# A change to a kernel

A Trainium2 kernel in raw Bass. Each change is traced through the code before it is run; then its result is given, and at the end why.

## The inputs

From the reference program:

~~~python
kernel_name = 'mk_flamingo_gated_d2_seqx_r8_2d81a1'
~~~

The reference program's inputs, by name, type and shape:

~~~text
x: float32 [8, 256, 128]
ctx_1024: float32 [8, 256, 128]
fside_BxS2_0: float32 [8, 256]
mask_BxS2_bk0: bool [8, 256]
g_xattn: float32 [2]
g_ffn: float32 [2]
L0_xattn_Wq: float32 [128, 128]
L0_xattn_bq: float32 [128]
L0_xattn_Wk: float32 [128, 128]
L0_xattn_bk: float32 [128]
L0_xattn_Wv: float32 [128, 128]
L0_xattn_bv: float32 [128]
L0_xattn_Wo: float32 [128, 128]
L0_xattn_bo: float32 [128]
L0_ffn_weight: float32 [128, 128]
L0_ffn_bias: float32 [128]
L1_xattn_Wq_w: float32 [128, 128]
L1_xattn_Wq_b: float32 [128]
L1_xattn_Wkv_w: float32 [256, 128]
L1_xattn_Wkv_b: float32 [256]
L1_xattn_out_w: float32 [128, 128]
L1_xattn_out_b: float32 [128]
L1_ffn_Wr: float32 [8, 128]
L1_ffn_br: float32 [8]
L1_ffn_W1: float32 [8, 512, 128]
L1_ffn_b1: float32 [8, 512]
L1_ffn_W2: float32 [8, 128, 512]
L1_ffn_b2: float32 [8, 128]
L1_ffn_gamma: float32 [128]
L1_ffn_beta: float32 [128]
~~~

## The kernel

This version passes the check below. Parts that the changes do not touch are left out, as marked.

~~~python
import numpy as np
import concourse.bass as bass
from concourse import mybir
from contextlib import ExitStack
F32 = mybir.dt.float32
F32R = mybir.dt.float32r
I32 = mybir.dt.int32
U32 = mybir.dt.uint32
U8 = mybir.dt.uint8
ALU = mybir.AluOpType
ACT = mybir.ActivationFunctionType
AX = mybir.AxisListType.X
B, S, D, H, E, F = 8, 256, 128, 16, 8, 512
HD = D // H
NB = D // 32
FB = F // 128
SCALE = HD ** -0.5
FAR = 1e30
EPS = 1e-5
ROW_MAX, ROW_BIAS = 24, 25
def columns(widths):
    at, n = {}, 0
    for name, w in widths:
        at[name] = (n, n + w)
        n += w
    return at, n
CONST_AT, NCONST = columns([("ident", 128), ("qaux", 1), ("kaux", 1), ("iota", E), ("b1", E * FB), ("b2", E), ("bq", 2),
                            ("bk", 2), ("gates", 4), ("bv", 2 * 128), ("ffn_b", 128), ("gamma", 128), ("beta", 128),
                            ("br", E)])
SEL_AT, NSEL = columns([("sel", 4 * 4 * 128), ("auxsel", 128), ("eye", 128), ("causal", 64), ("wsel", E * 128)])
def program(nc, x, ctx_in, side_col, mask_col, side_row, mask_row, const, selectors, w_attn, w_ffn, w_router, w1, w2, out):
    stack = ExitStack()
    with stack:
        def sb(name, shape, dt=F32):
            return stack.enter_context(nc.sbuf_tensor(name, shape, dt))
        def sem(name):
            return stack.enter_context(nc.semaphore(name))
        cst = sb("cst", [128, NCONST])
        rnd = sb("rnd", [128, NSEL], F32R)
        def c(name):
            a, b = CONST_AT[name]
            return cst[:, a:b]
        def cr(name):
            a, b = SEL_AT[name]
            return rnd[:, a:b]
# ... lines 46 to 51 left out
        wdT = sb("wdT", [128, 128])
# ... lines 53 to 56 left out
        gate = sb("gate", [128, 4])
# ... lines 58 to 77 left out
        x2 = sb("x2", [128, 2, D])
# ... lines 79 to 82 left out
        def two(name, shape, dt=F32):
            return [sb(f"{name}{l}", shape, dt) for l in range(2)]
# ... lines 85 to 96 left out
        P = sb("P", [128, 2, 4, 4, S])
# ... lines 98 to 112 left out
        xd = sb("xd", [128, 2 * NB, 32])
        xdT = sb("xdT", [128, S])
# ... lines 115 to 144 left out
        SC = stack.enter_context(nc.psum_tensor("SC", [128, 4, 512], F32))
        PV = stack.enter_context(nc.psum_tensor("PV", [128, 512], F32))
        HP = stack.enter_context(nc.psum_tensor("HP", [128, 2, 512], F32))
        OP = stack.enter_context(nc.psum_tensor("OP", [128, 512], F32))
        names = """apart const_in sel_in bias_rows bias_row_in attn0_w_in attn1_w_in ffn_w_in router_w_in w1_in w1_split w2_in side_in x_in ctx_in_ xres_sb rounded ones_set
            gates_done prep_step pool_prep wd_quant wdT_ps wdT_sb batch_bias
            lnx_stats lnx_veps lnx_rstd lnf_stats lnf_veps lnf_rstd lny_stats lny_veps lny_rstd lnz_stats lnz_veps lnz_rstd
            xf_sb x3n_sb ctxT_ps ctx0_sb ctx1_sb p_masked pvs_sb x1_sb x2_sb x3_sb x1b_sb xd_sb xdT_ps xdT_sb ffn_ps
            next_step attn0_step attn1_step x3T_ps x3T_sb x3h_sb x3l_sb xb3_sb logits_ps gap_sb egap_sb weights_sb wT_ps wT_sb wbc_ps wbc_sb
            h_ps relu_sb o_ps te_sb acc_sb zT_ps z_stats z_veps z_rstd zn_sb zg_sb out_sb stored moe_step""".split()
        s = {n: sem(n) for n in names}
        for n in """xn_sb k_ps v_ps xnT_ps xnT_sb q_ps k_hi q_hi k_lo q_lo v_sb kstack_ps qstack_ps kstack_sb qstack_sb
                s_ps s_max mxT_ps mneg_sb max_row st_ps exp_sb pv_ps on_sb y_ps""".split():
            s[n] = [sem(f"{n}{l}") for l in range(2)]
        NEXT_STEPS, ATTN0_STEPS, ATTN1_STEPS, MOE_STEPS = 2, 18, 4, 14
        S0_STEPS = ((), (), (0, 2), (4, 5), (6,), (7,), (8,), (9,))
        MID_STEPS = ((10,), (11,), (12,), (), (13, 14))
        X_STEPS = ((15,), (16,), (17,), (18,), (19,), (20,), (21,), (22,), (23,))
        A1_STEPS = ((24,), (26,), (), (), (), (), (25,), (27,))
        TAIL_STEPS = ((28,), (), (30,), (), (29,), (), (31,), (33,), (35,))
        PROJECT_AT, PROJECT_STEP = 4, 23
        def pair_of(n, other):
            return n % 2 if other is None else 0
        def first_of(b):
            return isinstance(b, int) and b == 0
        def counted(eng, semaphore, base):
            n = [0]
            def done(ins):
                n[0] += 1
                return ins.then_inc(semaphore, 1)
            def settle(apart=False):
                (wait_apart(eng, semaphore, base + n[0]) if apart else eng.wait_ge(semaphore, base + n[0]))
            return done, settle, n
        def wait_apart(eng, semaphore, value):
            eng.wait_ge(semaphore, value)
            if not isinstance(value, int):
                eng.sem_inc(s["apart"])
        def per_block(t, nb):
            return t[:, 0:nb].unsqueeze(2).to_broadcast([128, nb, 32])
        def fp6_scale(dve, done, settle, src, nb):
            v = slice(0, nb)
            done(dve.tensor_reduce(bmax[:, v], src, AX, ALU.max, apply_absolute_value=True))
            settle()
            done(dve.tensor_scalar(scl[:, v], bmax[:, v], 1.0 / 7.5, 1e-30, ALU.mult, ALU.max))
            settle()
            done(dve.reciprocal(rscl[:, v], scl[:, v]))
            settle()
            done(dve.tensor_tensor(yq[:, v], src, per_block(rscl, nb), ALU.mult))
        def fp6_round(dve, done, settle, nb, dst, last):
            v = slice(0, nb)
            settle()
            done(dve.tensor_scalar(eb[:, v], yq[:, v].bitcast(I32), 0x7F800000, None, ALU.bitwise_and))
            settle()
            done(dve.tensor_scalar(eb[:, v].bitcast(F32), eb[:, v].bitcast(F32), 1.0, 4.0, ALU.max, ALU.min))
            settle()
            done(dve.tensor_scalar(ib[:, v], eb[:, v], -1.0, float(257 << 23), ALU.mult, ALU.add))
            done(dve.tensor_tensor(ps_[:, v], eb[:, v].bitcast(F32), per_block(scl, nb), ALU.mult))
            settle()
            done(dve.tensor_tensor(yq[:, v], yq[:, v], ib[:, v].bitcast(F32), ALU.mult))
            settle()
            done(dve.tensor_scalar(rq[:, v], yq[:, v], 12582912.0, -12582912.0, ALU.add, ALU.add))
            settle()
            done(dve.tensor_tensor(yq[:, v], rq[:, v], yq[:, v], ALU.subtract))
            settle()
            done(dve.scalar_tensor_tensor(yq[:, v], yq[:, v], 0.5, rq[:, v], ALU.is_ge, ALU.subtract))
            settle()
            dve.scalar_tensor_tensor(dst, yq[:, v], -0.125, ps_[:, v], ALU.mult, ALU.mult).then_inc(last, 1)
        def q_range(l, kt):
            return (0, S) if l == 1 else ((0, 192), (128, 256))[kt]
        def unit(n):
            return n // 4, (n // 2) % 2, n % 2
        def flat(t):
            return t[:].rearrange("p q d -> p (q d)")
        def stages(enter, body, loop):
            enter(0)
            body(0, None, None, 1)
            body(1, 0, None, 2)
            with loop(0, B - 3) as m:
                body(m + 2, m + 1, m, m + 3)
            body(B - 1, B - 2, B - 3, None)
            body(None, B - 1, B - 2, None)
            body(None, None, B - 1, None)
        block = stack.enter_context(nc.Block())
        @block.sync
        def _(sp):
            def load(b):
                sp.dma_start(xin[:], x[:, bass.ds(b, 1)].rearrange("p o q d -> p (o q) d")).then_inc(s["x_in"], 16)
                sp.dma_start(cin[:], ctx_in[:, bass.ds(b, 1)].rearrange("p o q d -> p (o q) d")).then_inc(s["ctx_in_"], 16)
            def max_rows(b, l):
                sp.wait_ge(s["mneg_sb"][l], b + 1)
                for i in range(4):
                    r = 32 * i + ROW_MAX
                    sp.dma_start(qs[l][r:r + 1, :, :].bitcast(F32),
                                 mneg[l][4 * i:4 * i + 4, :].bitcast(F32)).then_inc(s["max_row"][l], 16)
            def store(m):
                wait_apart(sp, s["out_sb"], m + 2)
                sp.dma_start(out[:, bass.ds(m, 1)].rearrange("p o q d -> p (o q) d"), outt[:]).then_inc(s["stored"], 16)
            def body(b0, b1, m, nxt):
                if nxt is not None:
                    sp.wait_ge(s["ctxT_ps"], b0 + 1)
                    sp.wait_ge(s["xn_sb"][0], b0 + 1)
                    wait_apart(sp, s["xres_sb"], b0 + 1)
                    load(nxt)
                if b0 is not None:
                    max_rows(b0, 0)
                if b1 is not None:
                    max_rows(b1, 1)
                if m is not None:
                    store(m)
# ... lines 254 to 262 left out
            sp.dma_start(wrT[:], w_router).then_inc(s["router_w_in"], 16)
            for half in range(2):
                n = E * FB // 2
                sp.dma_start(w1_raw[half].rearrange("p (n m) -> p n m", m=128),
                             w1[:, n * half:n * half + n]).then_inc(s["w1_in"], 16)
            sp.dma_start(w2s[:], w2).then_inc(s["w2_in"], 16)
            sp.wait_ge(s["bias_rows"], 1)
# ... lines 270 to 273 left out
        def _(pe):
            def transpose2(dst, src):
                for t in range(2):
                    last = pe.transpose(dst[:, t * 128:(t + 1) * 128], src[:, t * 128:(t + 1) * 128], ident)
                return last
            def keys_values(b, l):
                pe.matmul(SC[:, 3, 0:S], wat[:, l, 1], ctxT[l][:], start=True, stop=True).then_inc(s["k_ps"][l], 1)
                for t in range(2):
                    last = pe.matmul(SC[:, 1, t * 128:(t + 1) * 128], ctxT[l][:, t * 128:(t + 1) * 128], wat[:, l, 2],
                                     start=True, stop=True)
                last.then_inc(s["v_ps"][l], 1)
            def turn_ctx(b):
                pe.wait_ge(s["ctx_in_"], 16 * b + 16)
                transpose2(SC[:, 1], flat(cin)).then_inc(s["ctxT_ps"], 1)
            def turn_x(b, l):
                pe.wait_ge(s["xn_sb"][l], b + 1)
                transpose2(SC[:, 0], flat(xn[l])).then_inc(s["xnT_ps"][l], 1)
            def queries(b, l):
                pe.wait_ge(s["xnT_sb"][l], b + 1)
                pe.matmul(SC[:, 2, 0:S], wat[:, l, 0], xnT[:], start=True, stop=True).then_inc(s["q_ps"][l], 1)
            def stack_keys(b, l, x2_of):
                if first_of(b) and l == 0:
                    pe.wait_ge(s["rounded"], 1)
                pe.wait_ge(s["k_lo"][l], b + 1)
                if l == 1:
                    pe.wait_ge(s["batch_bias"], 2 * b + 2)
                for half, bank in ((0, 3), (1, 0)):
                    if half == 1 and x2_of is not None:
                        pe.wait_ge(s["x2_sb"], x2_of + 1)
                    for tt in range(2):
                        o = SC[:, bank, tt * S:(tt + 1) * S]
                        t = 2 * half + tt
                        pe.matmul(o, sel[:, 2, t], kh[:], start=True, stop=False)
                        last = pe.matmul(o, sel[:, 3, t], kl[:], start=False, stop=l == 0)
                        if l == 1:
                            last = pe.matmul(o, cr("auxsel")[0:1, :], kbrow[:], start=False, stop=True)
                    last.then_inc(s["kstack_ps"][l], 1)
            def stack_queries(b, l):
                pe.wait_ge(s["q_lo"][l], b + 1)
                pe.wait_ge(s["v_sb"][l], 2 * b + 2)
                for half, bank in ((0, 2), (1, 1)):
                    for tt in range(2):
                        o = SC[:, bank, tt * S:(tt + 1) * S]
                        t = 2 * half + tt
                        pe.matmul(o, sel[:, 0, t], qh[:], start=True, stop=False)
                        last = pe.matmul(o, sel[:, 1, t], ql[:], start=False, stop=True)
                    last.then_inc(s["qstack_ps"][l], 1)
            def score_unit(b, l, n, pair, single=False):
                if n == 0:
                    pe.wait_ge(s["kstack_sb"][l], 2 * b + 2)
                    pe.wait_ge(s["qstack_sb"][l], 2 * b + 2)
                qt, tp, u = unit(n)
                if single and n >= 1:
                    pe.wait_ge(s["s_max"][l], 8 * b + n)
                elif n >= 2:
                    pe.wait_ge(s["s_max"][l], 8 * b + n - 1)
                nk = 128 if l == 0 and qt == 0 else S
                masked = l == 0 and qt == 1
                for tt in range(2):
                    for i in (2 * u, 2 * u + 1):
                        r = slice(32 * i, 32 * i + 32)
                        last = pe.matmul(SC[:, 2 * pair + i % 2, tt * S:tt * S + nk], qs[l][r, 2 * tp + tt, qt * 128:qt * 128 + 128],
                                         ks[l][r, 2 * tp + tt, 0:nk], start=True, stop=not masked, skip_group_check=masked)
                if masked:
                    for i in (2 * pair, 2 * pair + 1):
                        last = pe.matmul(SC[:, i].rearrange("p (t k) -> p t k", t=2)[:, :, 128:192], cr("eye"),
                                         cr("causal").unsqueeze(1).to_broadcast([128, 2, 64]),
                                         start=False, stop=True, skip_group_check=True)
                last.then_inc(s["s_ps"][l], 1)
            def max_out(b, l):
                pe.wait_ge(s["s_max"][l], 8 * b + 8)
                dst = PV if l == 0 else SC[:, 0]
                for qt in range(2):
                    last = pe.transpose(dst[0:H, qt * 128:qt * 128 + 128], mx[l][:, qt].rearrange("p i t -> p (i t)"), ident)
                last.then_inc(s["mxT_ps"][l], 1)
            def attend_unit(b, l, n, pair, single=False):
                if n == 0:
                    pe.wait_ge(s["max_row"][l], 64 * b + 64)
                tp, kt, u = unit(n)
                if single and n >= 1:
                    pe.wait_ge(s["exp_sb"][l], 8 * b + n)
                elif n >= 2:
                    pe.wait_ge(s["exp_sb"][l], 8 * b + n - 1)
                a, z = q_range(l, kt)
                for tt in range(2):
                    for i in (2 * u, 2 * u + 1):
                        r = slice(32 * i, 32 * i + 32)
                        last = pe.matmul(SC[:, 2 * pair + i % 2, tt * S:tt * S + z - a], ks[l][r, 2 * tp + tt, kt * 128:kt * 128 + 128],
                                         qs[l][r, 2 * tp + tt, a:z], start=True, stop=True)
                last.then_inc(s["st_ps"][l], 1)
            def weigh(b, l, n):
# ... lines 365 to 370 left out
                for tt in range(2):
                    for ii in range(2):
                        i, t, j = 2 * u + ii, 2 * tp + tt, 2 * ii + tt
                        for a, z in parts:
                            last = pe.matmul(PV[32 * j:32 * j + 32, tp * S + a:tp * S + z], vst[l][:, kt, 4 * i + t],
                                             P[:, kt, 2 * tp + u, 2 * ii + tt, a:z], start=(kt == 0 and u == 0),
                                             stop=(kt == 1 and u == 1), skip_group_check=True)
                if n == 7:
                    last.then_inc(s["pv_ps"][l], 1)
            def project(b, l, dst):
                pe.wait_ge(s["on_sb"][l], b + 1)
                for qt in range(2):
                    for ab in range(2):
                        last = pe.matmul(dst[:, qt * 128:qt * 128 + 128], on[l][:, ab, qt * 128:qt * 128 + 128],
                                         wat[:, l, 3 + ab], start=(ab == 0), stop=(ab == 1))
                last.then_inc(s["y_ps"][l], 1)
            def ffn_turn(b):
                pe.wait_ge(s["xd_sb"], b + 1)
                transpose2(SC[:, 0], xd[:].rearrange("p n k -> p (n k)")).then_inc(s["xdT_ps"], 1)
            def ffn_out(b):
                pe.wait_ge(s["xdT_sb"], b + 1)
                for qt in range(2):
                    last = pe.matmul(SC[:, 0, qt * 128:qt * 128 + 128], xdT[:, qt * 128:qt * 128 + 128], wdT[:],
                                     start=True, stop=True)
                last.then_inc(s["ffn_ps"], 1)
            def moe_in(m):
                pe.wait_ge(s["x3n_sb"], m + 1)
                transpose2(HP[:, 0], flat(x3n)).then_inc(s["x3T_ps"], 1)
            def logits(m):
                pe.wait_ge(s["x3T_sb"], m + 1)
                for qt in range(2):
                    last = pe.matmul(PV[:, qt * E:qt * E + E], x3T[:, qt * 128:qt * 128 + 128], wrT[:],
                                     start=True, stop=True)
                last.then_inc(s["logits_ps"], 1)
            def moe_weights(m, g):
                if g == 0:
                    pe.wait_ge(s["weights_sb"], m + 1)
                    for qt in range(2):
                        last = pe.transpose(PV[0:2 * E, qt * 128:qt * 128 + 128], wc[:, qt].bitcast(F32), ident)
                    last.then_inc(s["wT_ps"], 1)
                    pe.wait_ge(s["wT_sb"], m + 1)
                else:
                    pe.wait_ge(s["wbc_sb"], 4 * m + g)
                for e in (2 * g, 2 * g + 1):
                    last = pe.matmul(PV[:, (e % 2) * S:(e % 2) * S + S], wsel[0:2 * E, e], wT[:], start=True, stop=True)
                last.then_inc(s["wbc_ps"], 1)
            def step(m, g, b0):
# ... lines 418 to 429 left out
                if g % 2 == 1 and e >= 1:
                    if p == 0 and e >= 2:
                        pe.wait_ge(s["te_sb"], E * m + e - 1)
                    if e == 1 and p == 0:
                        pe.wait_ge(s["zn_sb"], m + 1)
                    if g == PROJECT_STEP + 2 and b0 is not None:
                        pe.wait_ge(s["x1_sb"], b0 + 1)
                    pe.wait_ge(s["relu_sb"], 4 * E * m + 4 * (e - 1) + 2 * p + 2)
                    for k in (2 * p, 2 * p + 1):
                        last = pe.matmul(OP[:, 0:S], w2s[:, FB * (e - 1) + k], hbuf[:, (e - 1) % 2, k],
                                         start=(k == 0), stop=(k == FB - 1))
                    if p == 1:
                        last.then_inc(s["o_ps"], 1)
            def moe_out(m):
                pe.wait_ge(s["acc_sb"], E * m + E)
                transpose2(OP, acc[:]).then_inc(s["zT_ps"], 1)
            def enter(b):
                turn_ctx(b)
                pe.wait_ge(s["ctx0_sb"], b + 1)
                keys_values(b, 0)
                turn_x(b, 0)
                queries(b, 0)
                stack_keys(b, 0, None)
                stack_queries(b, 0)
                for n in range(2):
                    score_unit(b, 0, n, n % 2)
            def body(b0, b1, m, nxt):
                def steps(gs):
                    for g in gs if m is not None else ():
                        step(m, g, b0)
                for n in range(8):
                    if b0 is not None and n >= 2:
                        score_unit(b0, 0, n, n % 2)
                    if m is not None:
                        if n == 0:
# ... lines 465 to 470 left out
                if b0 is not None:
                    if m is not None:
                        pe.wait_ge(s["wbc_sb"], 4 * m + 4)
                    max_out(b0, 0)
                if b1 is not None:
                    pe.wait_ge(s["ctx1_sb"], b1 + 1)
                    keys_values(b1, 1)
                    turn_x(b1, 1)
                steps(MID_STEPS[0])
                if b1 is not None:
                    queries(b1, 1)
                steps(MID_STEPS[1])
                if b1 is not None:
                    stack_keys(b1, 1, None)
                steps(MID_STEPS[2])
                if b1 is not None:
                    stack_queries(b1, 1)
                steps(MID_STEPS[3])
                if b1 is not None:
                    score_unit(b1, 1, 0, 0)
                steps(MID_STEPS[4])
                if b1 is not None:
                    score_unit(b1, 1, 1, pair_of(1, b0), single=b0 is not None)
                for n in range(8):
                    if b0 is not None:
                        attend_unit(b0, 0, n, 1 - pair_of(n, b1), single=b1 is not None)
                    steps(X_STEPS[n])
                    if b1 is not None and n < 6:
                        score_unit(b1, 1, n + 2, pair_of(n, b0), single=b0 is not None)
                    if b1 is not None and n == 6:
                        max_out(b1, 1)
                    if b0 is not None and n >= 1:
                        if n == 1:
                            pe.wait_ge(s["mneg_sb"][0], b0 + 1)
                        weigh(b0, 0, n - 1)
                steps(X_STEPS[8])
                if b0 is not None:
                    weigh(b0, 0, 7)
                for n in range(8):
                    if b1 is not None:
                        if n == 1 and b0 is not None:
                            pe.wait_ge(s["exp_sb"][0], 8 * b0 + 8)
                        attend_unit(b1, 1, n, n % 2)
                    if b1 is not None and n >= 2:
                        if n == 2 and b0 is not None:
                            pe.wait_ge(s["pvs_sb"], b0 + 1)
                        weigh(b1, 1, n - 2)
                    if n == PROJECT_AT and b0 is not None:
                        if m is not None:
                            pe.wait_ge(s["te_sb"], E * m + (PROJECT_STEP + 1) // 4 - 1)
                        project(b0, 0, OP[:, S:2 * S])
                    steps(A1_STEPS[n])
                if b1 is not None:
                    weigh(b1, 1, 6)
                if nxt is not None:
                    turn_ctx(nxt)
                steps(TAIL_STEPS[0])
                if b1 is not None:
                    weigh(b1, 1, 7)
                steps(TAIL_STEPS[1])
                if first_of(b0):
                    pe.wait_ge(s["wd_quant"], 1)
                    pe.transpose(SC[:, 3, 0:128], wdq[:], ident).then_inc(s["wdT_ps"], 1)
                    pe.wait_ge(s["wdT_sb"], 1)
                if nxt is not None:
                    pe.wait_ge(s["ctx0_sb"], nxt + 1)
                    keys_values(nxt, 0)
                steps(TAIL_STEPS[2])
                if nxt is not None:
                    turn_x(nxt, 0)
                steps(TAIL_STEPS[3])
                if nxt is not None:
                    queries(nxt, 0)
                if b0 is not None:
                    ffn_turn(b0)
                steps(TAIL_STEPS[4])
                if b0 is not None:
                    ffn_out(b0)
                steps(TAIL_STEPS[5])
                if b1 is not None:
                    project(b1, 1, PV[:, 0:S])
                steps(TAIL_STEPS[6])
                if nxt is not None:
                    stack_keys(nxt, 0, b0)
                steps(TAIL_STEPS[7])
                if nxt is not None:
                    stack_queries(nxt, 0)
                steps(TAIL_STEPS[8])
                for n in range(2):
                    if nxt is not None:
                        score_unit(nxt, 0, n, n % 2)
                if m is not None:
                    moe_out(m)
                if first_of(b0):
                    pe.wait_ge(s["attn1_w_in"], 16)
                    pe.wait_ge(s["router_w_in"], 16)
# ... lines 567 to 572 left out
        def _(act):
            def ctx_keep(b, b1):
                if b1 is not None:
                    act.wait_ge(s["v_ps"][1], b1 + 1)
                act.activation(ctxT[1][:], ctxT[0][:], ACT.Copy).then_inc(s["ctx1_sb"], 1)
            def ctx_turned(b):
                act.wait_ge(s["ctxT_ps"], b + 1)
                if not first_of(b):
                    act.wait_ge(s["ctx1_sb"], b)
                act.activation(ctxT[0][:], SC[:, 1, 0:S], ACT.Copy).then_inc(s["ctx0_sb"], 1)
            def keys(b, l):
                act.wait_ge(s["k_ps"][l], b + 1)
                act.activation(kh[:], SC[:, 3, 0:S], ACT.Identity, bias=c("bk")[:, l:l + 1]).then_inc(s["k_hi"][l], 1)
            def x_turned(b, l):
                act.wait_ge(s["xnT_ps"][l], b + 1)
                act.activation(xnT[:], SC[:, 0, 0:S], ACT.Copy).then_inc(s["xnT_sb"][l], 1)
            def queries(b, l):
                act.wait_ge(s["q_ps"][l], b + 1)
                act.activation(qh[:], SC[:, 2, 0:S], ACT.Identity, bias=c("bq")[:, l:l + 1]).then_inc(s["q_hi"][l], 1)
            def stacks(b, l):
                for half, bank in ((0, 3), (1, 0)):
                    act.wait_ge(s["kstack_ps"][l], 2 * b + half + 1)
                    act.activation(ks[l][:, 2 * half:2 * half + 2].rearrange("p t k -> p (t k)"), SC[:, bank],
                                   ACT.Identity, bias=c("kaux")).then_inc(s["kstack_sb"][l], 1)
                for half, bank in ((0, 2), (1, 1)) if l == 0 else ():
                    act.wait_ge(s["qstack_ps"][0], 2 * b + half + 1)
                    act.activation(qs[0][:, 2 * half:2 * half + 2].rearrange("p t q -> p (t q)"), SC[:, bank],
                                   ACT.Identity, bias=c("qaux")).then_inc(s["qstack_sb"][0], 1)
            def max_out(b, l):
                act.wait_ge(s["mxT_ps"][l], b + 1)
                act.activation(mneg[l][:], (PV if l == 0 else SC[:, 0])[0:H, 0:S], ACT.Copy, scale=-1.0).then_inc(s["mneg_sb"][l], 1)
            def exp_unit(b, l, n, pair):
                tp, kt, u = unit(n)
                a, z = q_range(l, kt)
                act.wait_ge(s["st_ps"][l], 8 * b + n + 1)
                scores = SC[:, 2 * pair:2 * pair + 2].rearrange("p i (t q) -> p i t q", t=2)[:, :, :, 0:z - a]
                more = {"bias": ebias[:, kt:kt + 1]} if l == 1 else {}
                act.activation(P[:, kt, 2 * tp + u, :, a:z].rearrange("p (i t) q -> p i t q", i=2), scores, ACT.Exp,
                               scale=SCALE, **more).then_inc(s["exp_sb"][l], 1)
            def step(m, g):
                e, p = g // 4, (g % 4) // 2
                if g % 2 == 0 and e < E:
                    act.wait_ge(s["h_ps"], 2 * E * m + 2 * e + p + 1)
                    if e >= 2 and p == 0:
                        act.wait_ge(s["o_ps"], E * m + e - 1)
                    for k in range(2):
                        f = 2 * p + k
                        act.activation(hbuf[:, e % 2, f], HP[:, p, k * S:(k + 1) * S], ACT.Relu,
                                       bias=c("b1")[:, FB * e + f:FB * e + f + 1]).then_inc(s["relu_sb"], 1)
            def enter(b):
                ctx_turned(b)
                keys(b, 0)
                x_turned(b, 0)
                queries(b, 0)
                stacks(b, 0)
            def body(b0, b1, m, nxt):
                def steps(gs):
                    for g in gs if m is not None else ():
                        step(m, g)
                if b0 is not None:
# ... lines 633 to 635 left out
                for n in range(8):
                    if m is not None:
# ... lines 638 to 644 left out
                        if n == 4:
                            act.wait_ge(s["wT_ps"], m + 1)
                            act.activation(wT[:], PV[0:2 * E, 0:S], ACT.Copy).then_inc(s["wT_sb"], 1)
                        if n >= 4:
                            g = n - 4
                            act.wait_ge(s["wbc_ps"], 4 * m + g + 1)
                            act.activation(wbc[:, 2 * g:2 * g + 2].rearrange("p e q -> p (e q)"), PV[:],
                                           ACT.Copy).then_inc(s["wbc_sb"], 1)
                    steps(S0_STEPS[n])
                if b0 is not None:
                    max_out(b0, 0)
                if b1 is not None:
                    keys(b1, 1)
                    x_turned(b1, 1)
                steps(MID_STEPS[0])
                if b1 is not None:
                    queries(b1, 1)
                steps(MID_STEPS[1])
                if b1 is not None:
                    stacks(b1, 1)
                for gs in MID_STEPS[2:]:
                    steps(gs)
                if b0 is not None:
                    ctx_keep(b0, b1)
                for n in range(8):
                    if b0 is not None:
                        exp_unit(b0, 0, n, 1 - pair_of(n, b1))
                    steps(X_STEPS[n])
                    if b1 is not None and n == 6:
                        max_out(b1, 1)
                steps(X_STEPS[8])
                if b0 is not None:
                    act.wait_ge(s["pv_ps"][0], b0 + 1)
                    act.activation(pvs[:], PV[:], ACT.Copy).then_inc(s["pvs_sb"], 1)
                for n in range(8):
                    if b1 is not None:
                        exp_unit(b1, 1, n, n % 2)
                    steps(A1_STEPS[n])
                if nxt is not None:
                    ctx_turned(nxt)
                steps(TAIL_STEPS[0])
                steps(TAIL_STEPS[1])
                if first_of(b0):
                    act.wait_ge(s["wdT_ps"], 1)
                    act.activation(wdT[:], SC[:, 3, 0:128], ACT.Copy).then_inc(s["wdT_sb"], 1)
                if nxt is not None:
                    keys(nxt, 0)
                steps(TAIL_STEPS[2])
                if nxt is not None:
                    x_turned(nxt, 0)
                steps(TAIL_STEPS[3])
                if nxt is not None:
                    queries(nxt, 0)
                if b0 is not None:
                    act.wait_ge(s["xdT_ps"], b0 + 1)
                    act.activation(xdT[:], SC[:, 0, 0:S], ACT.Copy).then_inc(s["xdT_sb"], 1)
                for gs in TAIL_STEPS[4:8]:
                    steps(gs)
                if nxt is not None:
                    stacks(nxt, 0)
                steps(TAIL_STEPS[8])
            act.wait_ge(s["const_in"], 16)
            act.activation(gate[:], c("gates"), ACT.Tanh).then_inc(s["gates_done"], 1)
            stages(enter, body, act.Fori)
        @block.vector
        def _(dve):
            def spread(src, name, done, settle):
                for qt in range(2):
                    done(dve.bn_stats(stats[name][:, qt], src[:, qt]))
                settle(apart=True)
                for qt in range(2):
                    last = dve.bn_aggr(mv[name][:, qt], stats[name][:, qt])
                last.then_inc(s[name + "_stats"], 1)
            def center(src, b, name, dst, dst_sem):
                dve.wait_ge(s[name + "_rstd"], b + 1)
                for qt in range(2):
                    last = dve.tensor_scalar(dst[:, qt], src[:, qt], mv[name][:, qt, 0:1], rstd[name][:, qt:qt + 1],
                                             ALU.subtract, ALU.mult)
                last.then_inc(dst_sem, 1)
            def batch_bias(b):
                if not first_of(b):
                    dve.wait_ge(s["exp_sb"][1], 8 * b)
                dve.tensor_copy(ebias[:], ebc[:, bass.ds(b, 1)].rearrange("p o k -> p (o k)")).then_inc(s["batch_bias"], 1)
                dve.tensor_copy(kbrow[:], kbr[:, bass.ds(b * S, S)].bitcast(F32)).then_inc(s["batch_bias"], 1)
            def keys_values(b, l):
                dve.wait_ge(s["k_hi"][l], b + 1)
                dve.scalar_tensor_tensor(kl[:], SC[:, 3, 0:S], c("bk")[:, l:l + 1], kh[:].bitcast(F32),
                                         ALU.add, ALU.subtract).then_inc(s["k_lo"][l], 1)
                dve.wait_ge(s["v_ps"][l], b + 1)
                if first_of(b):
                    dve.wait_ge(s["ones_set"], 4)
                for slot in range(2):
                    hs = slice(8 * slot, 8 * slot + 8)
                    dve.tensor_tensor(
                        vst[l][:, :, hs, 8 * slot:8 * slot + 8],
                        SC[:, 1, 0:S].rearrange("p (k h d) -> p k h d", k=2, d=HD)[:, :, hs],
                        c("bv")[:, 128 * l:128 * l + 128].rearrange("p (o h d) -> p o h d", o=1, d=HD)[:, :, hs].to_broadcast([128, 2, 8, HD]),
                        ALU.add).then_inc(s["v_sb"][l], 1)
            def queries(b, l):
                dve.wait_ge(s["q_hi"][l], b + 1)
                dve.scalar_tensor_tensor(ql[:], SC[:, 2, 0:S], c("bq")[:, l:l + 1], qh[:].bitcast(F32),
                                         ALU.add, ALU.subtract).then_inc(s["q_lo"][l], 1)
            def stacks(b, l):
                for half, bank in ((0, 2), (1, 1)):
                    dve.wait_ge(s["qstack_ps"][l], 2 * b + half + 1)
                    dve.tensor_scalar(qs[l][:, 2 * half:2 * half + 2].rearrange("p t q -> p (t q)"), SC[:, bank],
                                      c("qaux"), None, ALU.add).then_inc(s["qstack_sb"][l], 1)
# ... lines 752 to 765 left out
            def sums(src, done, settle):
                done(dve.stream_shuffle(sh[:], src[:], [16 + r % 16 for r in range(32)]))
                settle()
                done(dve.reciprocal(rsh[:], sh[:]))
            def normalize(l, src, settle):
                settle()
                dve.tensor_tensor(on[l][:].rearrange("p a q -> p (a q)"), src[:], rsh[:], ALU.mult).then_inc(s["on_sb"][l], 1)
            def router(m, done, settle):
                dve.wait_ge(s["logits_ps"], m + 1)
# ... lines 775 to 803 left out
            def step(m, g):
                if g % 4 == 3 and g >= 7:
                    e = g // 4 - 1
                    if e % 2 == 0:
                        dve.wait_ge(s["wbc_sb"], 4 * m + e // 2 + 1)
                    dve.wait_ge(s["o_ps"], E * m + e + 1)
                    if e >= 2:
                        dve.wait_ge(s["acc_sb"], E * m + e - 1)
                    dve.scalar_tensor_tensor(te[:, e % 2], OP[:, 0:S], c("b2")[:, e:e + 1], wbc[:, e],
                                             ALU.add, ALU.mult).then_inc(s["te_sb"], 1)
            def moe_spread(m, done, settle):
                dve.wait_ge(s["zT_ps"], m + 1)
                for qt in range(2):
                    done(dve.bn_stats(zst[:, qt], OP[:, qt * 128:qt * 128 + 128]))
                settle(apart=True)
                for qt in range(2):
                    last = dve.bn_aggr(zmv[:, qt], zst[:, qt])
                last.then_inc(s["z_stats"], 1)
            def moe_center(m):
                dve.wait_ge(s["z_rstd"], m + 1)
                for qt in range(2):
                    last = dve.tensor_scalar(zn[:, qt], OP[:, qt * 128:qt * 128 + 128], zmv[:, qt, 0:1], zrs[:, qt:qt + 1],
                                             ALU.subtract, ALU.mult)
                last.then_inc(s["zn_sb"], 1)
            def enter(b):
                done, settle, _ = counted(dve, s["next_step"], NEXT_STEPS * b)
                dve.wait_ge(s["x_in"], 16 * b + 16)
                spread(xin, "lnx", done, settle)
                center(xin, b, "lnx", xn[0], s["xn_sb"][0])
                keys_values(b, 0)
                queries(b, 0)
                dve.wait_ge(s["sel_in"], 16)
                dve.tensor_copy(rnd[:], sel_raw).then_inc(s["rounded"], 1)
                for n in range(2):
                    max_unit(b, 0, n, n % 2)
            def body(b0, b1, m, nxt):
                def steps(gs):
                    for g in gs if m is not None else ():
                        step(m, g)
# ... lines 843 to 862 left out
                if b1 is not None:
                    queries(b1, 1)
                steps(MID_STEPS[1])
                steps(MID_STEPS[2])
                if b1 is not None:
                    stacks(b1, 1)
                steps(MID_STEPS[3])
                if first_of(b0):
                    dve.wait_ge(s["w1_in"], 32)
                    for half in range(2):
                        n = E * FB // 2
                        hi, lo = (t[:, n * half:n * half + n].rearrange("p n m -> p (n m)") for t in (w1h, w1l))
                        dve.tensor_copy(hi, w1_raw[half]).then_inc(s["w1_split"], 1)
                        dve.wait_ge(s["w1_split"], 2 * half + 1)
                        dve.tensor_tensor(lo, w1_raw[half], hi.bitcast(F32), ALU.subtract).then_inc(s["w1_split"], 1)
                if b1 is not None:
                    max_unit(b1, 1, 0, 0)
                steps(MID_STEPS[4])
                if b1 is not None:
                    max_unit(b1, 1, 1, pair_of(1, b0))
                for n in range(8):
# ... lines 884 to 888 left out
                    if nxt is not None and n == 5:
                        center(xin, nxt, "lnx", xn[0], s["xn_sb"][0])
                    steps(X_STEPS[n])
                steps(X_STEPS[8])
                for n in range(8):
                    if n == 0 and b0 is not None:
                        wait_apart(dve, s["pvs_sb"], b0 + 1)
                        sums(pvs, a_done, a_settle)
                        normalize(0, pvs, a_settle)
                    if n == PROJECT_AT and b0 is not None:
                        dve.wait_ge(s["y_ps"][0], b0 + 1)
                        dve.scalar_tensor_tensor(x1[:], OP[:, S:2 * S].rearrange("p (q d) -> p q d", q=2), gate[:, 0:1],
                                                 xres[:], ALU.mult, ALU.add).then_inc(s["x1_sb"], 1)
                        dve.wait_ge(s["x1_sb"], b0 + 1)
                        spread(x1, "lnf", a_done, a_settle)
                        center(x1, b0, "lnf", xf, s["xf_sb"])
                        dve.wait_ge(s["xf_sb"], b0 + 1)
                        fp6_scale(dve, a_done, a_settle, xf[:].rearrange("p q (n k) -> p (q n) k", k=32), 2 * NB)
                    steps(A1_STEPS[n])
                if b0 is not None:
                    fp6_round(dve, a_done, a_settle, 2 * NB, xd[:], s["xd_sb"])
                steps(TAIL_STEPS[0])
                steps(TAIL_STEPS[1])
                if b1 is not None:
                    wait_apart(dve, s["pv_ps"][1], b1 + 1)
                    sums(PV, y_done, y_settle)
                steps(TAIL_STEPS[2])
                if b1 is not None:
                    normalize(1, PV, y_settle)
                if nxt is not None:
                    keys_values(nxt, 0)
                steps(TAIL_STEPS[3])
                if nxt is not None:
                    queries(nxt, 0)
                steps(TAIL_STEPS[4])
                steps(TAIL_STEPS[5])
                if b1 is not None:
                    dve.wait_ge(s["y_ps"][1], b1 + 1)
                    if not first_of(b1):
                        dve.wait_ge(s["xb3_sb"], b1)
                    dve.scalar_tensor_tensor(x3[:], PV[:, 0:S].rearrange("p (q d) -> p q d", q=2), gate[:, 2:3],
                                             x2[:], ALU.mult, ALU.add).then_inc(s["x3_sb"], 1)
                    dve.wait_ge(s["x3_sb"], b1 + 1)
                if b0 is not None:
                    dve.wait_ge(s["ffn_ps"], b0 + 1)
                    dve.wait_ge(s["x1b_sb"], b0 + 1)
                    dve.scalar_tensor_tensor(x2[:], SC[:, 0, 0:S].rearrange("p (q d) -> p q d", q=2), gate[:, 1:2],
                                             x1b[:], ALU.mult, ALU.add).then_inc(s["x2_sb"], 1)
                steps(TAIL_STEPS[6])
                if b1 is not None:
                    spread(x3, "lnz", y_done, y_settle)
                steps(TAIL_STEPS[7])
                if b0 is not None:
                    dve.wait_ge(s["x2_sb"], b0 + 1)
                    spread(x2, "lny", a_done, a_settle)
                if b1 is not None:
                    if not first_of(b1):
                        dve.wait_ge(s["x3T_ps"], b1)
                    center(x3, b1, "lnz", x3n, s["x3n_sb"])
                if b0 is not None:
                    center(x2, b0, "lny", xn[1], s["xn_sb"][1])
                steps(TAIL_STEPS[8])
                if nxt is not None:
                    max_unit(nxt, 0, 0, 0)
# ... lines 953 to 977 left out
            dve.wait_ge(s["ffn_w_in"], 16)
            fp6_scale(dve, p_done, p_settle, wfr[:].rearrange("p (n k) -> p n k", k=32), NB)
            fp6_round(dve, p_done, p_settle, NB, wdq[:].rearrange("p (n k) -> p n k", k=32), s["wd_quant"])
            dve.wait_ge(s["gates_done"], 1)
# ... lines 982 to 985 left out
        def _(pool):
            def root(name, k, mv_, ve, rs):
                wait_apart(pool, s[name + "_stats"], k)
                pool.tensor_scalar(ve[:].unsqueeze(2), mv_[:, :, 1:2], EPS, None, ALU.add).then_inc(s[name + "_veps"], 1)
                pool.wait_ge(s[name + "_veps"], k)
                pool.tensor_tensor(rs[:], ve[:], halfs[:], ALU.pow).then_inc(s[name + "_rstd"], 1)
            def ln(name, b):
                root(name, b + 1, mv[name], veps[name], rstd[name])
# ... lines 994 to 996 left out
                def keep(rows, q0, per_q, per_key, base):
                    blk = P[0:rows, kt, 2 * tp + u, :, q0:q0 + 64]
                    pool.affine_select(out=blk, in_=blk, pattern=[[0, 4], [per_q, 64]], compare_op=ALU.is_ge, fill=0.0,
                                       base=base, channel_multiplier=per_key).then_inc(s["p_masked"], 1)
# ... lines 1001 to 1006 left out
            def step(m, g):
                if g % 4 == 3 and g >= 7:
                    e = g // 4 - 1
                    pool.wait_ge(s["te_sb"], E * m + e + 1)
                    if e == 0:
                        pool.wait_ge(s["x3T_sb"], m + 1)
                    else:
                        pool.wait_ge(s["acc_sb"], E * m + e)
                    pool.tensor_tensor(acc[:], x3T[:] if e == 0 else acc[:], te[:, e % 2], ALU.add).then_inc(s["acc_sb"], 1)
            def body(b0, b1, m, nxt):
                def steps(gs):
                    for g in gs if m is not None else ():
                        step(m, g)
# ... lines 1020 to 1066 left out
            for src, dst, g in (("ffn_b", gfb, 1), ("gamma", ggam, 3), ("beta", gbet, 3)):
                pool.tensor_scalar(dst[:], c(src), gate[:, g:g + 1], None, ALU.mult).then_inc(s["pool_prep"], 1)
            pool.wait_ge(s["pool_prep"], 6)
            stages(lambda b: None, body, pool.Fori)
ORDER = np.concatenate([np.arange(0, 128), np.arange(192, 256), np.arange(128, 192)])
def head_of(tile, j, slot_):
    i, t = 2 * slot_ + j // 2, 2 * tile + j % 2
    return 4 * i + t
def tokens(a):
    return np.ascontiguousarray(a[:, ORDER].reshape(B, 2, 128, D).transpose(2, 0, 1, 3))
def constants(v):
    cst, selectors = np.zeros((128, NCONST), np.float32), np.zeros((128, NSEL), np.float32)
    def put(name, a):
        dst, (lo, hi) = (cst, CONST_AT[name]) if name in CONST_AT else (selectors, SEL_AT[name])
        a = np.asarray(a, np.float32)
        dst[0:a.shape[0], lo:hi] = a.reshape(a.shape[0], hi - lo)
# ... lines 1083 to 1108 left out
    put("iota", np.tile(np.arange(E), (128, 1)))
# ... lines 1110 to 1119 left out
def out_weight(w, b):
    o = np.zeros((128, 2, D), np.float32)
    for tile in range(2):
        for j in range(4):
            for slot_ in range(2):
                h, r = head_of(tile, j, slot_), 32 * j + 8 * slot_
                o[r:r + HD, tile] = w[HD * h:HD * h + HD]
    o[16, 0] = b
    return o
def kernel(**inputs):
# ... lines 1130 to 1150 left out
    args = [nc.dram_tensor(k, a.shape, mybir.dt.from_np(a.dtype), kind="ExternalInput").ap() for k, a in arrays.items()]
    args.append(nc.dram_tensor("out_0", (128, B, 2, D), F32, kind="ExternalOutput").ap())
# ... lines 1153 to 1157 left out
~~~

## The check

Each version is built for the chip and then run in the instruction-level simulator with its race detector on. The run must end, and the outputs must be finite and agree with the reference within bounds. A version can fail by a data race, a semaphore race, a deadlock, NaN or inf, wrong values, a read of memory that it has not written, or a refusal by the build. The simulator fills memory that was never written with NaN and refuses most reads of bytes that still belong to an earlier tile.

## Change 1, to the kernel above

~~~diff
--- before.py
+++ after.py
@@ -158,11 +158,11 @@
             s[n] = [sem(f"{n}{l}") for l in range(2)]
         NEXT_STEPS, ATTN0_STEPS, ATTN1_STEPS, MOE_STEPS = 2, 18, 4, 14
         S0_STEPS = ((), (), (0, 2), (4, 5), (6,), (7,), (8,), (9,))
-        MID_STEPS = ((10,), (11,), (12,), (), (13, 14))
-        X_STEPS = ((15,), (16,), (17,), (18,), (19,), (20,), (21,), (22,), (23,))
+        MID_STEPS = ((10,), (11,), (12,), (13,), (14, 15))
+        X_STEPS = ((16,), (17,), (18,), (19,), (20,), (21,), (22,), (23,), ())
         A1_STEPS = ((24,), (26,), (), (), (), (), (25,), (27,))
         TAIL_STEPS = ((28,), (), (30,), (), (29,), (), (31,), (33,), (35,))
-        PROJECT_AT, PROJECT_STEP = 4, 23
+        PROJECT_AT, PROJECT_STEP = 3, 23
         def pair_of(n, other):
             return n % 2 if other is None else 0
         def first_of(b):
@@ -291,15 +291,13 @@
             def queries(b, l):
                 pe.wait_ge(s["xnT_sb"][l], b + 1)
                 pe.matmul(SC[:, 2, 0:S], wat[:, l, 0], xnT[:], start=True, stop=True).then_inc(s["q_ps"][l], 1)
-            def stack_keys(b, l, x2_of):
+            def stack_keys(b, l):
                 if first_of(b) and l == 0:
                     pe.wait_ge(s["rounded"], 1)
                 pe.wait_ge(s["k_lo"][l], b + 1)
                 if l == 1:
                     pe.wait_ge(s["batch_bias"], 2 * b + 2)
                 for half, bank in ((0, 3), (1, 0)):
-                    if half == 1 and x2_of is not None:
-                        pe.wait_ge(s["x2_sb"], x2_of + 1)
                     for tt in range(2):
                         o = SC[:, bank, tt * S:(tt + 1) * S]
                         t = 2 * half + tt
@@ -390,7 +388,7 @@
             def ffn_out(b):
                 pe.wait_ge(s["xdT_sb"], b + 1)
                 for qt in range(2):
-                    last = pe.matmul(SC[:, 0, qt * 128:qt * 128 + 128], xdT[:, qt * 128:qt * 128 + 128], wdT[:],
+                    last = pe.matmul(PV[:, S + qt * 128:S + qt * 128 + 128], xdT[:, qt * 128:qt * 128 + 128], wdT[:],
                                      start=True, stop=True)
                 last.then_inc(s["ffn_ps"], 1)
             def moe_in(m):
@@ -449,7 +447,7 @@
                 keys_values(b, 0)
                 turn_x(b, 0)
                 queries(b, 0)
-                stack_keys(b, 0, None)
+                stack_keys(b, 0)
                 stack_queries(b, 0)
                 for n in range(2):
                     score_unit(b, 0, n, n % 2)
@@ -481,7 +479,7 @@
                     queries(b1, 1)
                 steps(MID_STEPS[1])
                 if b1 is not None:
-                    stack_keys(b1, 1, None)
+                    stack_keys(b1, 1)
                 steps(MID_STEPS[2])
                 if b1 is not None:
                     stack_queries(b1, 1)
@@ -494,11 +492,11 @@
                 for n in range(8):
                     if b0 is not None:
                         attend_unit(b0, 0, n, 1 - pair_of(n, b1), single=b1 is not None)
+                    if b1 is not None and n == 6:
+                        max_out(b1, 1)
                     steps(X_STEPS[n])
                     if b1 is not None and n < 6:
                         score_unit(b1, 1, n + 2, pair_of(n, b0), single=b0 is not None)
-                    if b1 is not None and n == 6:
-                        max_out(b1, 1)
                     if b0 is not None and n >= 1:
                         if n == 1:
                             pe.wait_ge(s["mneg_sb"][0], b0 + 1)
@@ -544,14 +542,16 @@
                 if b0 is not None:
                     ffn_turn(b0)
                 steps(TAIL_STEPS[4])
+                steps(TAIL_STEPS[5])
+                if b1 is not None:
+                    pe.wait_ge(s["on_sb"][1], b1 + 1)
                 if b0 is not None:
                     ffn_out(b0)
-                steps(TAIL_STEPS[5])
                 if b1 is not None:
                     project(b1, 1, PV[:, 0:S])
                 steps(TAIL_STEPS[6])
                 if nxt is not None:
-                    stack_keys(nxt, 0, b0)
+                    stack_keys(nxt, 0)
                 steps(TAIL_STEPS[7])
                 if nxt is not None:
                     stack_queries(nxt, 0)
@@ -669,9 +669,9 @@
                 for n in range(8):
                     if b0 is not None:
                         exp_unit(b0, 0, n, 1 - pair_of(n, b1))
-                    steps(X_STEPS[n])
                     if b1 is not None and n == 6:
                         max_out(b1, 1)
+                    steps(X_STEPS[n])
                 steps(X_STEPS[8])
                 if b0 is not None:
                     act.wait_ge(s["pv_ps"][0], b0 + 1)
@@ -904,15 +904,14 @@
                         center(x1, b0, "lnf", xf, s["xf_sb"])
                         dve.wait_ge(s["xf_sb"], b0 + 1)
                         fp6_scale(dve, a_done, a_settle, xf[:].rearrange("p q (n k) -> p (q n) k", k=32), 2 * NB)
-                    steps(A1_STEPS[n])
-                if b0 is not None:
-                    fp6_round(dve, a_done, a_settle, 2 * NB, xd[:], s["xd_sb"])
-                steps(TAIL_STEPS[0])
-                steps(TAIL_STEPS[1])
+                        fp6_round(dve, a_done, a_settle, 2 * NB, xd[:], s["xd_sb"])
+                    if n < 7:
+                        steps(A1_STEPS[n])
                 if b1 is not None:
                     wait_apart(dve, s["pv_ps"][1], b1 + 1)
                     sums(PV, y_done, y_settle)
-                steps(TAIL_STEPS[2])
+                for gs in A1_STEPS[7:] + TAIL_STEPS[0:3]:
+                    steps(gs)
                 if b1 is not None:
                     normalize(1, PV, y_settle)
                 if nxt is not None:
@@ -932,7 +931,7 @@
                 if b0 is not None:
                     dve.wait_ge(s["ffn_ps"], b0 + 1)
                     dve.wait_ge(s["x1b_sb"], b0 + 1)
-                    dve.scalar_tensor_tensor(x2[:], SC[:, 0, 0:S].rearrange("p (q d) -> p q d", q=2), gate[:, 1:2],
+                    dve.scalar_tensor_tensor(x2[:], PV[:, S:2 * S].rearrange("p (q d) -> p q d", q=2), gate[:, 1:2],
                                              x1b[:], ALU.mult, ALU.add).then_inc(s["x2_sb"], 1)
                 steps(TAIL_STEPS[6])
                 if b1 is not None:
~~~

### Trace

1. Hunks in order.
- Tables: steps 13 to 23 move one place earlier, `X_STEPS[8]` becomes `()`, `PROJECT_AT` goes from 4 to 3.
- `stack_keys`: parameter `x2_of` and the wait on `x2_sb` before the bank 0 half are removed, in all three calls.
- `ffn_out`: output moves from `SC[:, 0, 0:256]` to `PV[:, 256:512]`.
- PE: `max_out(b1, 1)` goes ahead of `X_STEPS[6]`; ACT likewise.
- PE tail: `steps(TAIL_STEPS[5])`, a new wait on `on_sb[1]`, then `ffn_out`, then `project(b1, 1, PV[:, 0:S])`.
- DVE: `fp6_round` follows `fp6_scale` inside the `PROJECT_AT` block; `sums(PV)` goes ahead of steps 27, 28 and 30.
- DVE: x2 reads `PV[:, S:2 * S]`.

2. Tables. Do the moved steps still meet their producers? `step` on DVE acts at g = 7, 11, 15, 19, 23, 27, 31, 35.
- PE step 13 (e=3, p=0) needs `te_sb` at 8m+2, from DVE step 11 in `MID_STEPS[1]`, and relu of step 8. Both are earlier.
- PE step 15, now in `MID_STEPS[4]`, needs relu of step 10. DVE step 15 sits after `max_unit(b1, 1, 0, 0)`, whose scores PE issued before, and needs `acc_sb` 8m+1, from Pool step 7.
- ACT step 16 needs `o_ps` at 8m+3, from PE step 15, issued before the X loop.
- PE step 17 (n=1) needs te 3, from DVE step 15. PE step 21 (n=5) needs te 4, from DVE step 19 at n=3. DVE may first wait for score unit 5, which PE issues at n=3.
- ACT step 20 (n=4) needs `o_ps` 4, from PE step 19 at n=3.
- PE and DVE step 23 both fall at n=7.
The printed waits form no cycle. The h part of PE's `step` and most of Pool's body are left out.

3. `PROJECT_AT` 3. PE at n=3 waits `te_sb` at 8m + 24//4 - 1 = 8m+5. That is DVE step 23 (e=4), issued in the X loop before DVE's A1 loop. `on_sb[0]` comes from DVE at n=0. DVE at n=3 waits `y_ps[0]`, and PE reaches `project` after `attend_unit` 3 and `weigh` 1, neither of which needs DVE's n=3 work.
The OP bank: the next PE write is step 25 at n=6, which waits `x1_sb` at b0+1 because g == 25. DVE's read of `OP[:, S:2 * S]` is therefore complete, and step 24 writes HP only.

4. The removed `x2_sb` wait. Who still uses SC bank 0 when `stack_keys(nxt, 0)` writes half 1? `ffn_turn` writes it and ACT reads it into `xdT`. `ffn_out`, earlier on PE, waits `xdT_sb` at b0+1, so the read is done. The earlier `xnT` read closes with `xnT_sb` in `queries`. DVE's x2 read no longer touches SC. Bank 3 is covered by `k_lo`. Without b0 the old wait was skipped too, and `xnT_sb` alone covers the bank.

5. `ffn_out` into PV: earlier readers. DVE reads PV in `sums` and `normalize(1, PV)`; the latter increments `on_sb[1]`, and the new `pe.wait_ge(s["on_sb"][1], b1 + 1)` stands before `ffn_out`. `normalize` itself first settles the shuffle and the reciprocal.
In body(0, None, None, 1) there is no b1. ACT's `pvs` copy is then the last PV reader; DVE waits `pvs_sb`, increments `on_sb[0]`, and PE's `project(b0, 0, ...)` waits that. Ordered.

6. PV bits and bank collisions. The Trainium skill's PSUM page says `first_mm` clears bits of the whole bank on the quadrants written, not data. Each `ffn_out` matmul is a complete group, and `weigh`'s groups ended before. `project` then runs its pairs ab=0, ab=1 in sequence, so no open sum is cut, and the FFN values in columns 256:512 remain.
Could DVE read PV while PE writes the same bank's other half? With b1, DVE waits `y_ps[1]`, on the last `project` matmul, before reading x3 and then x2; the tensor page states that matmuls complete in order. Without b1 only `ffn_out` writes, and `ffn_ps` covers it.

7. Next PV writes after the x2 read. Two cases.
- The next body has m: `logits` waits `x3T_sb`, which follows `moe_in`'s wait on `x3n_sb`. DVE issues `center(x3, ...)` after `dve.wait_ge(s["x2_sb"], b0 + 1)`, so that chain carries the x2 read.
- After body 0, m is None: the first PV write is `max_out(1, 0)`, which waits `s_max[0]` at 16. DVE's `max_unit(nxt, ...)` calls come after its wait on `x2_sb`. Ordered.
For the last pair, body(None, 7, 6, None) runs with m=6, so the first case holds.

8. `max_out(b1, 1)` at n=6. Scores 2 to 7 are issued at n=0 to 5, so `s_max` 8b+8 can be met. It writes `SC[:, 0]`. With b0 present, attend uses pair 1 (banks 2, 3), so bank 0 is free once the maxima are read. ACT reads it ahead of its step 22, in the matching order, so PE's step 22 does not sit between.

9. `fp6_round` moved. Step counts on `attn0_step`: sums 2, lnf 2, scale 4, round 8, lny 2, which is 18 = `ATTN0_STEPS`, in the same order as before. Its first `settle()` covers the last `yq` of `fp6_scale`. The old `xd` reader is the previous `ffn_turn`, complete because DVE waited `ffn_ps` a body earlier.

10. DVE step 27 behind `sums(PV)`. Could `pv_ps[1]` need it? PE before `weigh(b1, 1, 7)` runs steps 24 to 28; 25 needs te 5 and 27 none. ACT step 28 needs `o_ps` 8m+6, from PE step 27. PE's first need of te 6 is its step 29, after `weigh` 7. So DVE proceeds: sums, step 27, normalize, and PE's 29 precedes its `on_sb[1]` wait. DVE's `n < 7` loop drops no step, since `A1_STEPS[7:] + TAIL_STEPS[0:3]` holds 27, 28, 30. Pool step 27 now lands later; lnf precedes it on Pool, as old DVE order already needed lnf first. The rest of Pool's order is unseen.

11. Operands: the x2 instruction has one PSUM input, an SBUF scalar and an SBUF tensor, which the PSUM page allows. The `ffn_out` output is 128 fp32 columns within one bank. No allocation grows.

12. No fault follows from the printed lines. The riskiest new access is `ffn_out` into PV; it is closed in front by the `on_sb[1]` wait and behind by DVE's `x2_sb` wait before `x3n_sb` and `s_max`. Doubt remains over Pool's unseen iteration of the moved steps. The forecast is that the version passes.

Verdict before the run: it passes the check (chance of passing: 86 in 100).

### Result

The version passed the check.

## Why change 1 passed

A near version failed with a data race:

~~~text
PsumBankConflict: PSUM bank conflict (core 0): DVE READ(PV) and the earlier PE WRITE(PV) both use PSUM bank 4, partitions 0-31, and nothing orders them: the earlier instruction is PE instruction #445 and engine DVE is only synchronized with PE instructions through #443.
Prior Instruction I-720 :  PE Matmult out=[dt.float32@PV_set+384:[[512, 128], [1, 128]]] in=[dt.float32@wdT_set:[[128, 128], [1, 128]], dt.float32@xdT_set+128:[[256, 128], [1, 128]]] start_tensor_calc=True stop_tensor_calc=True tile_size=(128, 128) tile_position=(0, 0)  update:S[ffn_ps]++1
[cut]
~~~

From that version to this one:

~~~diff
--- before.py
+++ after.py
@@ -545,7 +545,9 @@
                 steps(TAIL_STEPS[5])
                 if b1 is not None:
+                    pe.wait_ge(s["on_sb"][1], b1 + 1)
+                if b0 is not None:
+                    ffn_out(b0)
+                if b1 is not None:
                     project(b1, 1, PV[:, 0:S])
-                if b0 is not None:
-                    ffn_out(b0)
                 steps(TAIL_STEPS[6])
                 if nxt is not None:
~~~

The fragile place is PV, one PSUM bank now holding both `project(b1, 1, PV[:, 0:S])` and `ffn_out` in columns 256 to 511. DVE reads x3 from the low half after only one wait on these matmuls, `dve.wait_ge(s["y_ps"][1], b1 + 1)`; it waits `ffn_ps` after that read. The rule, from the PSUM page of the Trainium skill: a TensorE write and a VectorE access collide on one bank and quadrant even at disjoint columns. Matmuls complete in program order, per its TensorE page.

Here `ffn_out` is issued before `project`, so `y_ps`, on the last project matmul, covers both. In front, `pe.wait_ge(s["on_sb"][1], b1 + 1)` keeps `ffn_out` behind `normalize(1, PV, y_settle)`, which reads the whole bank.

The near version issued `project` first. Its message names PE #445, the second `ffn_out` matmul (`PV_set+384`), with DVE synchronized through #443. That fits #443 as the last project matmul, which raises `y_ps`. The DVE read is likely the x3 read; its instruction is cut from the message, but the x2 read already waits `ffn_ps`. Moving `ffn_out` ahead of `project` removes the pair. The added `on_sb` wait then does what the wait inside `project` did for `ffn_out` before. The new order without that added wait is not run.

On a chip. No chip run of this version is shown, and a pass in the simulator leaves that open.

The trace in hindsight. The forecast was right. Step 6 decided it: it asked whether DVE could read one half of PV while PE writes the other, and closed it with `y_ps[1]` on the last project matmul plus in-order completion. Step 5 closed the front with `on_sb[1]`.

Step 1 is false in "steps 13 to 23 move one place earlier": step 14 stays in `MID_STEPS[4]`, which goes from `(13, 14)` to `(14, 15)`; only 13 and 15 to 23 move. Nothing rested on it.

Steps 2 and 10 leaned in part on left-out lines of `step`, the maxima and Pool's body. The pass settles, for the simulator, step 12's doubt over Pool's order.

To carry over. When a matmul output moves into a PSUM bank that another engine reads at other columns, check that each such read waits on the last matmul already queued for that bank, or on a later one, and that the new write waits for the bank's earlier readers.
